# Reworking the GpSimd queue's first phases: building and reading the node-to-slot map while the src rows are gathered

A Trainium2 kernel in raw Bass, reviewed for correctness before it was run.

## The reference

~~~python
import numpy as np
import jax
import jax.numpy as jnp
def _softmax(x, axis=-1):
    return jax.nn.softmax(x, axis=axis)
def _gelu(x):
    return jax.nn.gelu(x, approximate=True)
def _silu(x):
    return jax.nn.silu(x)
def _sigmoid(x):
    return jax.nn.sigmoid(x)
def _layernorm(x, axis=-1, eps=1e-05):
    m = jnp.mean(x, axis=axis, keepdims=True)
    v = jnp.var(x, axis=axis, keepdims=True)
    return (x - m) / jnp.sqrt(v + eps)
def _scatter_add(tgt, idx, src, axis=0):
    return tgt.at[idx].add(src)
def _segment_sum(src, seg, n):
    return jax.ops.segment_sum(src, seg, n)
kernel_name = 'mk_gnn_resnorm_d4_gnn_r64_8304db'
def setup_inputs(seed: int=0):
    np.random.seed(seed)
    _w = jnp.asarray
    def _rec_inputs():
        import jax
        import jax.numpy as jnp
        _gk = jax.random.key(seed)
        x = -0.000202 + 1 * jax.random.normal(jax.random.fold_in(_gk, 1), (100000, 64), jnp.float32)
        src = jax.random.randint(jax.random.fold_in(_gk, 2), (25000,), 0, 100000, jnp.int32)
        dst = jax.random.randint(jax.random.fold_in(_gk, 3), (25000,), 0, 100000, jnp.int32)
        _o = jnp.argsort(dst, stable=True)
        src = src[_o]
        dst = dst[_o]
        edge_attr_16 = 1.36993e-05 + 0.999972 * jax.random.normal(jax.random.fold_in(_gk, 12), (25000, 16), jnp.float32)
        edge_attr_32 = -9.77346e-05 + 0.999888 * jax.random.normal(jax.random.fold_in(_gk, 13), (25000, 32), jnp.float32)
        edge_attr_4 = jax.random.uniform(jax.random.fold_in(_gk, 14), (25000, 4), jnp.float32, 0.0, 1)
        return (x, src, dst, edge_attr_16, edge_attr_32, edge_attr_4)
    x, src, dst, edge_attr_16, edge_attr_32, edge_attr_4 = _rec_inputs()
    def _L0_gnn_setup():
        import jax, jax.numpy as jnp
        import numpy as np
        N = 100000
        E = 20000
        D_IN = 64
        D_OUT = 64
        D_EDGE = 16
        NEG_SLOPE = 0.01
        key = jax.random.key(seed)
        ks = jax.random.split(key, 8)
        x = jax.random.normal(ks[0], (N, D_IN), dtype=jnp.float32)
        edge_attr = jax.random.normal(ks[1], (E, D_EDGE), dtype=jnp.float32)
        src = jax.random.randint(ks[2], (E,), 0, N, dtype=jnp.int32)
        dst = jax.random.randint(ks[3], (E,), 0, N, dtype=jnp.int32)
        W1 = jax.random.normal(ks[4], (D_OUT, D_IN + D_EDGE), dtype=jnp.float32) * (2.0 / (D_OUT + D_IN + D_EDGE)) ** 0.5
        W2 = jax.random.normal(ks[5], (D_OUT, D_IN), dtype=jnp.float32) * (2.0 / (D_OUT + D_IN)) ** 0.5
        attn = jax.random.normal(ks[6], (D_OUT + D_IN,), dtype=jnp.float32) * (2.0 / (1 + D_OUT + D_IN)) ** 0.5
        bias = jnp.zeros((D_OUT,), dtype=jnp.float32)
        return {'x': x, 'edge_attr': edge_attr, 'src': src, 'dst': dst, 'W1': W1, 'W2': W2, 'attn': attn, 'bias': bias}
    _L0_gnn_all = _L0_gnn_setup()
    _L0_gnn_in = {k: v for k, v in _L0_gnn_all.items() if k in ('W1', 'W2', 'attn', 'bias')}
    del _L0_gnn_all
    def _L1_gnn_setup():
        import jax, jax.numpy as jnp
        import numpy as np
        N, E, D = (100000, 25000, 64)
        L = 3
        EPS = 1e-05
        def _layer_norm(h, g, b):
            mu = jnp.mean(h, axis=-1, keepdims=True)
            var = jnp.var(h, axis=-1, keepdims=True)
            return (h - mu) * jax.lax.rsqrt(var + EPS) * g + b
        key = jax.random.key(seed)
        ks = jax.random.split(key, 8)
        s = 0.05
        return {'x': jax.random.normal(ks[0], (N, D), jnp.float32), 'edge_src': jax.random.randint(ks[1], (E,), 0, N, jnp.int32), 'edge_dst': jax.random.randint(ks[2], (E,), 0, N, jnp.int32), 'w_l': (jax.random.normal(ks[3], (L, D, D)) * s).astype(jnp.float32), 'b_l': jnp.zeros((L, D), jnp.float32), 'w_r': (jax.random.normal(ks[4], (L, D, D)) * s).astype(jnp.float32), 'gamma': jnp.ones((L, D), jnp.float32), 'beta': jnp.zeros((L, D), jnp.float32), 'w_res': (jax.random.normal(ks[5], (D, D)) * s).astype(jnp.float32), 'b_res': jnp.zeros((D,), jnp.float32), 'w_fc': (jax.random.normal(ks[6], (D, D)) * s).astype(jnp.float32), 'b_fc': jnp.zeros((D,), jnp.float32)}
    _L1_gnn_all = _L1_gnn_setup()
    _L1_gnn_in = {k: v for k, v in _L1_gnn_all.items() if k in ('w_l', 'b_l', 'w_r', 'gamma', 'beta', 'w_res', 'b_res', 'w_fc', 'b_fc')}
    del _L1_gnn_all
    def _L2_gnn_setup():
        import jax, jax.numpy as jnp
        import numpy as np
        N_NODES = 50000
        N_EDGES = 12500
        NODE_DIM = 64
        MSG_DIM = 64
        EDGE_DIM = 4
        ROUNDS = 2
        def gru_cell(a, h, W_ih, W_hh, b_ih, b_hh):
            gi = a @ W_ih + b_ih
            gh = h @ W_hh + b_hh
            i_r, i_z, i_n = jnp.split(gi, 3, axis=1)
            h_r, h_z, h_n = jnp.split(gh, 3, axis=1)
            r = jax.nn.sigmoid(i_r + h_r)
            z = jax.nn.sigmoid(i_z + h_z)
            n = jnp.tanh(i_n + r * h_n)
            return (1.0 - z) * n + z * h
        key = jax.random.key(seed)
        ks = jax.random.split(key, 10)
        in_dim = 2 * NODE_DIM + EDGE_DIM
        return {'hv': jax.random.normal(ks[0], (N_NODES, NODE_DIM), dtype=jnp.float32), 'he': jax.random.uniform(ks[1], (N_EDGES, EDGE_DIM), dtype=jnp.float32), 'W_msg': jax.random.normal(ks[2], (ROUNDS, in_dim, MSG_DIM), dtype=jnp.float32) * 0.05, 'b_msg': jax.random.normal(ks[3], (ROUNDS, MSG_DIM), dtype=jnp.float32) * 0.05, 'W_ih': jax.random.normal(ks[4], (ROUNDS, MSG_DIM, 3 * NODE_DIM), dtype=jnp.float32) * 0.05, 'W_hh': jax.random.normal(ks[5], (ROUNDS, NODE_DIM, 3 * NODE_DIM), dtype=jnp.float32) * 0.05, 'b_ih': jax.random.normal(ks[6], (ROUNDS, 3 * NODE_DIM), dtype=jnp.float32) * 0.05, 'b_hh': jax.random.normal(ks[7], (ROUNDS, 3 * NODE_DIM), dtype=jnp.float32) * 0.05, 'src': jax.random.randint(ks[8], (N_EDGES,), 0, N_NODES, dtype=jnp.int64) if jax.config.jax_enable_x64 else jax.random.randint(ks[8], (N_EDGES,), 0, N_NODES).astype(jnp.int32), 'dst': jax.random.randint(ks[9], (N_EDGES,), 0, N_NODES).astype(jnp.int32)}
    _L2_gnn_all = _L2_gnn_setup()
    _L2_gnn_in = {k: v for k, v in _L2_gnn_all.items() if k in ('W_msg', 'b_msg', 'W_ih', 'W_hh', 'b_ih', 'b_hh')}
    del _L2_gnn_all
    def _L3_gnn_setup():
        import jax, jax.numpy as jnp
        import numpy as np
        N_NODES = 100000
        N_EDGES = 25000
        NODE_F = 64
        EDGE_F = 32
        OUT_F = 64
        HIDDEN = 2 * OUT_F
        IN_F = 2 * NODE_F + EDGE_F
        key = jax.random.key(seed)
        ks = jax.random.split(key, 8)
        nodes = jax.random.normal(ks[0], (N_NODES, NODE_F), dtype=jnp.float32)
        edges = jax.random.normal(ks[1], (N_EDGES, EDGE_F), dtype=jnp.float32)
        senders = jax.random.randint(ks[2], (N_EDGES,), 0, N_NODES, dtype=jnp.int32)
        receivers = jax.random.randint(ks[3], (N_EDGES,), 0, N_NODES, dtype=jnp.int32)
        W1 = jax.random.normal(ks[4], (IN_F, HIDDEN), dtype=jnp.float32) / np.sqrt(IN_F)
        b1 = jnp.zeros((HIDDEN,), dtype=jnp.float32)
        W2 = jax.random.normal(ks[5], (HIDDEN, OUT_F), dtype=jnp.float32) / np.sqrt(HIDDEN)
        b2 = jnp.zeros((OUT_F,), dtype=jnp.float32)
        Wn = jax.random.normal(ks[6], (NODE_F, OUT_F), dtype=jnp.float32) / np.sqrt(NODE_F)
        bn = jnp.zeros((OUT_F,), dtype=jnp.float32)
        return {'nodes': nodes, 'edges': edges, 'senders': senders, 'receivers': receivers, 'W1': W1, 'b1': b1, 'W2': W2, 'b2': b2, 'Wn': Wn, 'bn': bn}
    _L3_gnn_all = _L3_gnn_setup()
    _L3_gnn_in = {k: v for k, v in _L3_gnn_all.items() if k in ('W1', 'b1', 'W2', 'b2', 'Wn', 'bn')}
    del _L3_gnn_all
    return {'x': x, 'src': src, 'dst': dst, 'edge_attr_16': edge_attr_16, 'edge_attr_32': edge_attr_32, 'edge_attr_4': edge_attr_4, 'L0_gnn_W1': _L0_gnn_in['W1'], 'L0_gnn_W2': _L0_gnn_in['W2'], 'L0_gnn_attn': _L0_gnn_in['attn'], 'L0_gnn_bias': _L0_gnn_in['bias'], 'L1_gnn_w_l': _L1_gnn_in['w_l'], 'L1_gnn_b_l': _L1_gnn_in['b_l'], 'L1_gnn_w_r': _L1_gnn_in['w_r'], 'L1_gnn_gamma': _L1_gnn_in['gamma'], 'L1_gnn_beta': _L1_gnn_in['beta'], 'L1_gnn_w_res': _L1_gnn_in['w_res'], 'L1_gnn_b_res': _L1_gnn_in['b_res'], 'L1_gnn_w_fc': _L1_gnn_in['w_fc'], 'L1_gnn_b_fc': _L1_gnn_in['b_fc'], 'L2_gnn_W_msg': _L2_gnn_in['W_msg'], 'L2_gnn_b_msg': _L2_gnn_in['b_msg'], 'L2_gnn_W_ih': _L2_gnn_in['W_ih'], 'L2_gnn_W_hh': _L2_gnn_in['W_hh'], 'L2_gnn_b_ih': _L2_gnn_in['b_ih'], 'L2_gnn_b_hh': _L2_gnn_in['b_hh'], 'L3_gnn_W1': _L3_gnn_in['W1'], 'L3_gnn_b1': _L3_gnn_in['b1'], 'L3_gnn_W2': _L3_gnn_in['W2'], 'L3_gnn_b2': _L3_gnn_in['b2'], 'L3_gnn_Wn': _L3_gnn_in['Wn'], 'L3_gnn_bn': _L3_gnn_in['bn']}
def reference(x, src, dst, edge_attr_16, edge_attr_32, edge_attr_4, L0_gnn_W1, L0_gnn_W2, L0_gnn_attn, L0_gnn_bias, L1_gnn_w_l, L1_gnn_b_l, L1_gnn_w_r, L1_gnn_gamma, L1_gnn_beta, L1_gnn_w_res, L1_gnn_b_res, L1_gnn_w_fc, L1_gnn_b_fc, L2_gnn_W_msg, L2_gnn_b_msg, L2_gnn_W_ih, L2_gnn_W_hh, L2_gnn_b_ih, L2_gnn_b_hh, L3_gnn_W1, L3_gnn_b1, L3_gnn_W2, L3_gnn_b2, L3_gnn_Wn, L3_gnn_bn):
    import jax
    import jax.numpy as jnp
    def _L0_gnn_ref(x, edge_attr, src, dst, W1, W2, attn, bias):
        import jax, jax.numpy as jnp
        import numpy as np
        N = 100000
        E = 20000
        D_IN = 64
        D_OUT = 64
        D_EDGE = 16
        NEG_SLOPE = 0.01
        x_t = x @ W2.T
        x_l = x[src]
        x_r = x[dst]
        f_srt = jnp.concatenate([x_l, edge_attr], axis=-1) @ W1.T
        e = jax.nn.leaky_relu(jnp.concatenate([f_srt, x_r], axis=-1), NEG_SLOPE)
        logits = e @ attn
        seg_max = jax.ops.segment_max(logits, dst, num_segments=N)
        seg_max = jnp.where(jnp.isfinite(seg_max), seg_max, 0.0)
        expd = jnp.exp(logits - seg_max[dst])
        denom = jax.ops.segment_sum(expd, dst, num_segments=N)
        alpha = expd / denom[dst]
        msgs = x_t[src] * alpha[:, None]
        h = jax.ops.segment_sum(msgs, dst, num_segments=N)
        return h + bias
    def _L1_gnn_ref(x, edge_src, edge_dst, w_l, b_l, w_r, gamma, beta, w_res, b_res, w_fc, b_fc):
        import jax, jax.numpy as jnp
        import numpy as np
        N, E, D = (100000, 25000, 64)
        L = 3
        EPS = 1e-05
        def _layer_norm(h, g, b):
            mu = jnp.mean(h, axis=-1, keepdims=True)
            var = jnp.var(h, axis=-1, keepdims=True)
            return (h - mu) * jax.lax.rsqrt(var + EPS) * g + b
        n = x.shape[0]
        deg = jax.ops.segment_sum(jnp.ones(edge_dst.shape, x.dtype), edge_dst, num_segments=n)
        inv_deg = jnp.where(deg > 0, 1.0 / jnp.maximum(deg, 1.0), 0.0)[:, None]
        for i in range(L):
            residual = x @ w_res + b_res if i == 0 else x
            agg = jax.ops.segment_sum(x[edge_src], edge_dst, num_segments=n) * inv_deg
            h = agg @ w_l[i] + b_l[i] + x @ w_r[i]
            h = jax.nn.relu(_layer_norm(h, gamma[i], beta[i]))
            x = h + residual
        return x @ w_fc + b_fc
    def _L2_gnn_ref(hv, he, W_msg, b_msg, W_ih, W_hh, b_ih, b_hh, src, dst):
        import jax, jax.numpy as jnp
        import numpy as np
        N_NODES = 50000
        N_EDGES = 12500
        NODE_DIM = 64
        MSG_DIM = 64
        EDGE_DIM = 4
        ROUNDS = 2
        def gru_cell(a, h, W_ih, W_hh, b_ih, b_hh):
            gi = a @ W_ih + b_ih
            gh = h @ W_hh + b_hh
            i_r, i_z, i_n = jnp.split(gi, 3, axis=1)
            h_r, h_z, h_n = jnp.split(gh, 3, axis=1)
            r = jax.nn.sigmoid(i_r + h_r)
            z = jax.nn.sigmoid(i_z + h_z)
            n = jnp.tanh(i_n + r * h_n)
            return (1.0 - z) * n + z * h
        N = hv.shape[0]
        src = src.astype(jnp.int32)
        dst = dst.astype(jnp.int32)
        rounds = W_msg.shape[0]
        for t in range(rounds):
            m_in = jnp.concatenate([hv[src], hv[dst], he], axis=1)
            msg = m_in @ W_msg[t] + b_msg[t]
            a = jax.ops.segment_sum(msg, dst, num_segments=N)
            hv = gru_cell(a, hv, W_ih[t], W_hh[t], b_ih[t], b_hh[t])
        return hv
    def _L3_gnn_ref(nodes, edges, senders, receivers, W1, b1, W2, b2, Wn, bn):
        import jax, jax.numpy as jnp
        import numpy as np
        N_NODES = 100000
        N_EDGES = 25000
        NODE_F = 64
        EDGE_F = 32
        OUT_F = 64
        HIDDEN = 2 * OUT_F
        IN_F = 2 * NODE_F + EDGE_F
        n_nodes = nodes.shape[0]
        sender_features = nodes[senders]
        receiver_features = nodes[receivers]
        concat = jnp.concatenate([sender_features, receiver_features, edges], axis=-1)
        h = jax.nn.relu(concat @ W1 + b1)
        messages = h @ W2 + b2
        aggregated = jax.ops.segment_sum(messages, receivers, num_segments=n_nodes)
        degree = jax.ops.segment_sum(jnp.ones((receivers.shape[0],), dtype=messages.dtype), receivers, num_segments=n_nodes)
        aggregated = aggregated / jnp.maximum(degree, 1.0)[:, None]
        new_nodes = aggregated + (nodes @ Wn + bn)
        return new_nodes
    x = _layernorm(x + _L0_gnn_ref(x, edge_attr_16, src, dst, L0_gnn_W1, L0_gnn_W2, L0_gnn_attn, L0_gnn_bias), axis=-1)
    x = _layernorm(x + _L1_gnn_ref(x, src, dst, L1_gnn_w_l, L1_gnn_b_l, L1_gnn_w_r, L1_gnn_gamma, L1_gnn_beta, L1_gnn_w_res, L1_gnn_b_res, L1_gnn_w_fc, L1_gnn_b_fc), axis=-1)
    x = _layernorm(x + _L2_gnn_ref(x, edge_attr_4, L2_gnn_W_msg, L2_gnn_b_msg, L2_gnn_W_ih, L2_gnn_W_hh, L2_gnn_b_ih, L2_gnn_b_hh, src, dst), axis=-1)
    x = _layernorm(x + _L3_gnn_ref(x, edge_attr_32, src, dst, L3_gnn_W1, L3_gnn_b1, L3_gnn_W2, L3_gnn_b2, L3_gnn_Wn, L3_gnn_bn), axis=-1)
    return x
_drawn_inputs = setup_inputs
def setup_inputs(seed=0):
    import zlib
    import numpy as np
    out = dict(_drawn_inputs(seed))
    spreads = {'L0_gnn_bias': (0.0, 0.1),
     'L1_gnn_b_l': (0.0, 0.1),
     'L1_gnn_gamma': (1.0, 0.2),
     'L1_gnn_beta': (0.0, 0.1),
     'L1_gnn_b_res': (0.0, 0.1),
     'L1_gnn_b_fc': (0.0, 0.1),
     'L3_gnn_b1': (0.0, 0.346),
     'L3_gnn_b2': (0.0, 0.278),
     'L3_gnn_bn': (0.0, 0.1)}
    factors = {'edge_attr_4': 24.072, 'L2_gnn_b_msg': 8.0, 'L2_gnn_b_hh': 4.459, 'edge_attr_16': 2.698}
    for name, (base, spread) in spreads.items():
        noise = np.random.default_rng([zlib.crc32(name.encode()), seed]).standard_normal(out[name].shape)
        drawn = base * np.exp(spread * noise) if base else spread * noise
        out[name] = jnp.asarray(drawn.astype(out[name].dtype))
    for name, factor in factors.items():
        out[name] = (out[name] * factor).astype(out[name].dtype)
    return out
~~~

## The kernel before

This version passed the check below.

Parts that the change does not touch are left out, as marked.

~~~python
from contextlib import ExitStack
import concourse.bass as bass
from concourse import mybir
F32 = mybir.dt.float32
I32 = mybir.dt.int32
ALU = mybir.AluOpType
ACT = mybir.ActivationFunctionType
P = 128
D = 64
H = 2
COLS = 512
TILE = H * COLS
Q = COLS // P
B = 4
M = 2
EPS = 1e-5
BIG = 1e30
OUTSIDE = 1 << 20
def build(nc, a, out):
    N = a["x"].shape[0]
    E = a["src"].shape[0]
    TM = -(-N // TILE)
    TE = -(-E // TILE)
    SLOTS = TE * TILE
    LAST_E = E - (TE - 1) * TILE
    LAST_P = LAST_E // Q
# ... lines 27 to 36 left out
    PHASES = [
# ... lines 38 to 50 left out
    STEP = {"src": (1, 2), "d0": (1, 1), "d1": (2, 1), "d2": (2, 1), "d3": (1, 1), "d4": (1, 1), "d5": (1, 1),
            "d6": (1, 0)}
    NODES = {ph: f"nodes_{ph}" for ph, (_, batches) in STEP.items() if batches}
# ... lines 54 to 62 left out
    NODE_INC = 4
# ... lines 64 to 75 left out
    ROUNDS = {"src": 10, "d0": 6, "d1": 3, "d2": 3, "d3": 4, "d4": 4, "d5": 5, "d6": 5, "nodes": 11}
    SCANS = [("d0", 4)] + [(f"d{k}", 1) for k in (1, 2, 3)] + [("d4", 2), ("d5", 2), ("d6", 1)]
# ... lines 78 to 83 left out
    LOADS = {"d0": 4, "d1": 3, "d2": 3, "d3": 4, "d4": 5, "d5": 6, "d6": 5}
    GATHERS = {"src": 8, "d0": 16, "d1": 8, "d2": 8, "d3": 8, "d4": 8, "d5": 8, "d6": 16}
    STORES = {"src": 6, "d0": 2, "d1": 2, "d2": 2, "d3": 2, "d4": 2, "d5": 2}
    KEEPS = {"d0": 4, "d1": 1, "d2": 1, "d3": 1, "d4": 1, "d5": 1}
    SCATTERS = {"d6": 8}
# ... lines 89 to 95 left out
    with ExitStack() as ctx:
        def sb(name, shape, dt=F32):
            return ctx.enter_context(nc.sbuf_tensor(name, shape, dt))
        def dram(name, shape, dt=F32):
            return nc.dram_tensor(name, shape, dt, kind="Internal").ap()
        def sem(name):
            return ctx.enter_context(nc.semaphore(name))
        S = {k: sem(k) for k in count}
# ... lines 104 to 130 left out
        Z, R, W = (ring(n, M, M) for n in "ZRW")
        rows2, edges, SAME, DEG, MSG = (ring(n, B) for n in ("rows2", "edges", "SAME", "DEG", "MSG"))
        IDS = ring("IDS", B, 0, COLS + 1, I32)
        XS, EF, AG, DN, DC = (ring(n, 2) for n in ("XS", "EF", "AG", "DN", "DC"))
        MX = ring("MX", 2, 0, COLS + 1)
        carry = sb("carry", [P, 1])
        def banks(name):
            b = [ctx.enter_context(nc.psum_tensor(f"{name}{b}", [P, COLS], F32)) for b in range(4)]
            return b[:2] * 2 + b[2:]
        PA, PB = banks("PA"), banks("PB")
        NT = 10
# ... lines 142 to 160 left out
        NC = 8
# ... lines 162 to 175 left out
        weight_loads = []
        def load_block(name, src, row=0, k=D):
            for h in range(H):
                weight_loads.append((wraw[h * D + row:h * D + row + k, names.index(name), h * D:h * D + src.shape[-1]],
# ... lines 180 to 218 left out
        block = ctx.enter_context(nc.Block())
        def take_turns(ph, t, edge_rounds, node_rounds, fresh, last=False):
            fours, batches = STEP[ph]
            pairs = [(t, range(0, 1))] if last else [(t + i * B, bs) for i in range(fours)
# ... lines 223 to 235 left out
            assert next(edge, "over") == "over" and next(node, "over") == "over"
        def each_step(eng, ph, edge_rounds, node_rounds=None, peel=False, fresh=lambda: None):
            size = STEP[ph][0] * B
            if peel:
# ... lines 240 to 247 left out
        def per(ph):
            return NODE_INC if is_nodes(ph) else 1
        def node_place(ph, at, per_batch):
            t, j = at
            fours, batches = next(STEP[p] for p in NODES if NODES[p] == ph)
# ... lines 253 to 267 left out
        def wait_phase(eng, ph, stage):
            k = kind(ph, stage)
            eng.wait_ge(S[k], base[ph, k] + turns[ph, k] * tiles_of[ph])
        def settle(eng):
            eng.sem_inc(passed, 1)
        def wait_loaded(eng, ph, t, b):
# ... lines 274 to 293 left out
        def _(pe):
# ... lines 295 to 305 left out
            mm(PB[2][:, 0:P], wat["w2"], centre[:, :], start=True, stop=True)
            mm(PB[2][:, P:P + NC], centre[:, :], bias[:, 0:NC], start=True, stop=True).then_inc(prep_pe, 1)
            pe.wait_ge(prep_dve, 2)
            def turn_in(ph, t, b, src, bank, order, stage):
                for q in range(Q):
                    o = bank[b][:, q * P:(q + 1) * P] if order == "any" else bank[b][:, q::Q]
# ... lines 312 to 320 left out
            def variance(ph, t, bs, l):
                for b in bs:
                    wait(pe, ph, f"squared{l}", t, b)
                    mm(PB[b][:, :], mean_block[:, :], R[b][:, :], start=True, stop=True)\
                        .then_inc(sem_of(ph, "variance"), per(ph))
            def product(ph, t, bs, bank, pairs, stage, waits):
                for b in bs:
                    for w in waits:
# ... lines 329 to 331 left out
                    last.then_inc(sem_of(ph, stage), per(ph))
            def norm_of(ph, t, bs, l, pairs, waits):
                product(ph, t, bs, PA, pairs, f"centred{l}", waits)
                variance(ph, t, bs, l)
            def sage_layer(ph, t, bs, i, waits, mean):
                st = X if i == 0 else Y
                pairs = [(wc[f"wr{i}"], st)] + ([(wc[f"wl{i}"], AG)] if mean else [])
                norm_of(ph, t, bs, 1 + i, pairs, waits + (["mean"] if mean else []))
                if i == 0:
                    product(ph, t, bs, PB, [(wat["wres"], X)], "residual_mm", ["logvar1"])
# ... lines 342 to 470 left out
            def d6(t, bs):
# ... lines 472 to 483 left out
                for b in bs:
                    wait(pe, "d6", "hidden_relu0", t, b)
                    mm(PA[b][0:D, :], w3o[:, :], Z[b][:, :], start=True, stop=True)
                    wait(pe, "d6", "hidden_relu1", t, b)
                    mm(PA[b][D:P, :], w3o[:, :], W[b][:, :], start=True, stop=True).then_inc(S["message"], 1)
                yield
                norm_of("d6", t, bs, 6, [(wc["wn"], X), (centre[:, :], AG)], ["mean"])
# ... lines 491 to 495 left out
        def _(act):
            fn = nc.scalar.activation
            def per_tile(ph, t, bs, stage, waits, op):
                for b in bs:
                    for w in waits:
# ... lines 501 to 503 left out
            def log_exp_tables():
                if not tables["log_exp"]:
                    nc.scalar.preload_act_table_set("natural_log_exp_and_others")
                tables["log_exp"] = True
            def norm_of(ph, t, bs, l, bias_id=None):
                log_exp_tables()
                c = norm_bias[l if bias_id is None else bias_id]
# ... lines 511 to 526 left out
            def rows_out(ph, t, bs, level, k):
                for b in bs:
# ... lines 529 to 532 left out
                    wait_stored(act, ph, t, b, k)
                    fn(rows_o[b][:, :], PB[b][:, :], ACT.Copy).then_inc(sem_of(ph, "rows_out"), per(ph))
            act.wait_ge(zeroed, 1)
            for to, from_ in weight_loads[1::2]:
                nc.scalar.dma_start(to, from_).then_inc(weights_in, 16)
            act.wait_ge(prep_dve, 3)
            def chain(ph, t, bs, saving):
# ... lines 540 to 577 left out
            def d0(t, bs):
# ... lines 579 to 592 left out
                for b in bs:
                    wait_scans(act, "d0", t, b, 3)
                    wait(act, "d0", "logits", t, b)
                    fn(W[b][:, :], DN[b][:, :], ACT.Ln).then_inc(S["log_den"], 1)
                per_tile("d0", t, bs, "inv_den", ["log_den"],
                         lambda b: fn(W[b][:, :], W[b][:, :], ACT.Exp, scale=-1.0))
                yield
# ... lines 600 to 617 left out
            def gru_phase(ph, r):
                def rounds(t, bs):
                    yield
                    per_tile(ph, t, bs, "message_in", ["message"], lambda b: fn(MSG[b][:, :], PA[b][:, :], ACT.Copy))
                    yield
                    gates(ph, t, bs, r, True)
                    yield
                    if r == 1:
# ... lines 626 to 632 left out
            def d6(t, bs):
                edge_inputs("d6", t, bs, Y)
                yield
                for h, (bank, hid) in enumerate(((PA, Z), (PB, W))):
                    per_tile("d6", t, bs, f"hidden_relu{h}", ["hidden_mm"],
                             lambda b: fn(hid[b][:, :], bank[b][:, :], ACT.Relu, bias=b1col[:, :]))
                yield
# ... lines 640 to 643 left out
                yield
            each_step(act, "d6", d6, peel=True, fresh=fresh)
        @block.vector
        def _(dve):
# ... lines 648 to 656 left out
            dve.wait_ge(id_steps, 1)
            v.tensor_scalar(mean_block[:, :], ones_block[:, :], 1.0 / D, None, ALU.mult).then_inc(id_steps, 1)
            dve.wait_ge(id_steps, 2)
            dve.wait_ge(zeroed, 2)
            v.tensor_tensor(centre[:, :], ident[:, :], mean_block[:, :], ALU.subtract).then_inc(consts, 1)
            dve.wait_ge(weights_in, 16 * n_weight_dmas)
            v.tensor_scalar(att_f[:, :], ones_block[:, :], bcol["att_f"], None, ALU.mult)
            v.tensor_scalar(att_r[:, :], ones_block[:, :], bcol["att_r"], None, ALU.mult)
            i = cols.index("b3")
            v.tensor_tensor(bias[:, i:i + 1], bcol["bn"], bcol["b2"], ALU.add)
            for r in range(2):
                for k, g in enumerate("rz"):
                    v.tensor_tensor(gate_b[:, 2 * r + k:2 * r + k + 1], bcol[f"ih_{g}{r}"], bcol[f"hh_{g}{r}"], ALU.add)
            dve.wait_ge(prep_pe, 1)
# ... lines 671 to 685 left out
            last.then_inc(prep_dve, 1)
            g = lambda n: ids[n][:, :]
            dve.wait_ge(ids_in, 16 * n_id_loads)
            dve.wait_ge(iota_done, 1)
            v.tensor_tensor(idf[:, :], g("dst_of"), g("dst_next"), ALU.is_equal)
            v.tensor_scalar(g("dst_row"), g("dst_of"), 0.0, None, ALU.max).then_inc(ids_ready, 1)
            dve.wait_ge(ids_ready, 1)
            v.scalar_tensor_tensor(g("put_row"), idf[:, :], float(OUTSIDE), g("dst_of"), ALU.mult, ALU.add)\
                .then_inc(ids_ready, 1)
            def norm_of(ph, t, bs, l, dst, bias_id=None):
                c = norm_bias[l if bias_id is None else bias_id]
                for b in bs:
                    wait(dve, ph, f"rstd{l}", t, b)
# ... lines 699 to 744 left out
            def chain(ph, t, bs):
# ... lines 746 to 753 left out
                for r in range(2):
                    gates(ph, t, bs, r, False)
                    if r == 1:
                        sum_x(ph, t, bs)
# ... lines 758 to 764 left out
            def nodes_of(ph):
                return lambda t: chain(NODES[ph], t, range(B, B + M))
            each_step(dve, "src", lambda t, bs: chain("src", t, bs), nodes_of("src"))
            def scan(ph, t, b, k, dst, decay, data, op0=ALU.mult, op1=ALU.add, shift=0):
                scans = scan_base[ph][1]
                last = COLS - 1 + shift
                for h in range(H):
                    r, other = slice(h * D, h * D + D), slice((1 - h) * D, (1 - h) * D + D)
                    from_ = dst[(b - 1) % B] if h == 0 else dst[b]
                    n = scan_place(ph, t, b, k) + h
                    dve.wait_ge(scanned, t * (2 * scans) + (n + 1))
                    v.tensor_copy(carry[r, :], from_[other, last:last + 1]).then_inc(carried, 1)
                    dve.wait_ge(carried, t * (2 * scans) + (n + 1))
                    v.tensor_tensor_scan(dst[b][r, shift:shift + COLS], decay[b][r, :], data(b)[r, :], carry[r, :],
                                         op0, op1).then_inc(scanned, 1)
            def d0(t, bs):
                ph = "d0"
                for b in bs:
                    wait_loaded(dve, ph, t, b)
                    if not (isinstance(t, int) and t == 0):
                        dve.wait_ge(kept[b], t * (4 * KEEPS[ph]) + 1)
                    v.tensor_tensor(SAME[b][:, :], IDS[b][:, 0:COLS], IDS[b][:, 1:COLS + 1], ALU.is_equal)\
                        .then_inc(S["same"], 1)
                yield
                for b in bs:
                    wait(dve, ph, "hidden_mm", t, b)
                    wait(dve, ph, "x_in", t, b)
                    v.tensor_scalar(Z[b][:, :], PA[b][:, :], 0.01, None, ALU.mult).then_inc(S["small_slope"], 1)
                    v.scalar_tensor_tensor(W[b][:, :], X[b][:, :], 0.01, X[b][:, :], ALU.mult, ALU.max)
                    wait(dve, ph, "small_slope", t, b)
# ... lines 795 to 798 left out
                for b in bs:
# ... lines 800 to 803 left out
                    for h in range(H):
                        r, other = slice(h * D, h * D + D), slice((1 - h) * D, (1 - h) * D + D)
                        from_ = MX[(b - 1) % B] if h == 0 else MX[b]
                        last = v.tensor_copy(MX[b][r, 0:1], from_[other, COLS:COLS + 1])
                    last.then_inc(S["max_before"], 1)
                    v.tensor_tensor(R[b][:, :], PB[b][:, :], MX[b][:, 1:COLS + 1], ALU.subtract)\
# ... lines 810 to 813 left out
                    wait(dve, ph, "max_step", t, b)
                    v.tensor_scalar(DC[b][:, :], DC[b][:, :], 0.0, None, ALU.min).then_inc(S["max_shift"], 1)
                    scan(ph, t, b, 1, DEG, SAME, lambda b: ones)
                yield
# ... lines 818 to 834 left out
            each_step(dve, "d0", d0, nodes_of("d0"))
            dve.wait_ge(map_copied, 1 + 2 * TE)
            v.tensor_scalar(idf[:, :], g("src_map"), 0.0, None, ALU.is_equal)
            v.tensor_scalar(idf2[:, :], g("slot1"), float(SLOTS), None, ALU.add).then_inc(ids_ready, 1)
            dve.wait_ge(ids_ready, 3)
            v.tensor_tensor(idf2[:, :], idf2[:, :], idf[:, :], ALU.mult).then_inc(ids_ready, 1)
            dve.wait_ge(ids_ready, 4)
            v.scalar_tensor_tensor(g("src_slot"), g("src_map"), -1.0, idf2[:, :], ALU.add, ALU.add)
            v.tensor_scalar(g("dst_slot"), g("dst_map"), -1.0, 0.0, ALU.add, ALU.max).then_inc(ids_ready, 1)
            def gather_scan(ph, t, bs, invert):
                for b in bs:
# ... lines 846 to 851 left out
            AGS = DN
            def sage_phase(ph, i):
                def rounds(t, bs):
                    gather_scan(ph, t, bs, True)
                    yield
                    sage_layer(ph, t, bs, i)
# ... lines 858 to 865 left out
            def gru_phase(ph, r):
                st = X if r == 0 else Y
                def rounds(t, bs):
# ... lines 869 to 877 left out
                    yield
                    gates(ph, t, bs, r, True)
                    if r == 1:
                        sum_x(ph, t, bs)
# ... lines 882 to 907 left out
        def _(sp):
            dma = nc.sync.dma_start
            FW = TE * 8 + 1
            sp.wait_ge(fills, 3)
            dma(dst_pad.rearrange("(p c) -> p c", p=P), fill[:, 0, :]).then_inc(pad_filled, 16)
            dma(src_pad.rearrange("(p c) -> p c", p=P), fill[:, 1, 0:FW - 1]).then_inc(pad_filled, 16)
            dma(node_slot.rearrange("(p c) o -> p (c o)", p=80), zero_map[:, :]).then_inc(map_zero, 16)
            sp.wait_ge(zeroed, 1)
            for to, from_ in weight_loads[::2]:
                dma(to, from_).then_inc(weights_in, 16)
            def node_rows(first, m):
                if isinstance(first, int):
                    first = min(first + m * TILE, N - TILE)
                    return bass.ds(first, TILE)
                return bass.ds(first + m * TILE, TILE)
            def first_node(ph, at):
                return node_place(ph, at, M * TILE)
            def is_last(ph, at):
                return isinstance(at[0], int) and first_node(ph, at) == (TM - M) * TILE
            def load_nodes(first):
                for m in range(M):
                    dma(rows[B + m][:, :], a["x"][node_rows(first, m), :].rearrange("(p j) f -> p (j f)", p=P))\
                        .then_inc(loaded[B + m], 16)
            load_nodes(0)
            sp.wait_ge(pad_filled, 32)
            dma(dst_pad[1:1 + E].rearrange("(a c) -> a c", a=8), a["dst"].rearrange("(a c) -> a c", a=8))\
                .then_inc(pad_put, 16)
            dma(src_pad[0:E].rearrange("(a c) -> a c", a=8), a["src"].rearrange("(a c) -> a c", a=8))\
                .then_inc(pad_put, 16)
            sp.wait_ge(pad_put, 32)
            for name, src, off in (("dst_of", dst_pad, 1), ("dst_next", dst_pad, 2), ("src_of", src_pad, 0)):
                v = src[off:off + SLOTS].rearrange("(g h p q) -> h p g q", h=H, p=P, q=Q)
                for h in range(H):
                    dma(ids[name][:, :].rearrange("p (g h q) -> p g h q", h=H, q=Q)[:, :, h, :], v[h]).then_inc(ids_in, 16)
            dma(ids["src_rows"][:, :].rearrange("p (g j) -> p g j", j=8),
                src_pad[0:SLOTS].rearrange("(g p j) -> p g j", p=P, j=8)).then_inc(ids_in, 16)
            def next_nodes(ph, at):
                ph = NODES[ph]
                if not is_last(ph, at):
                    wait(sp, ph, "turned_in", at, B + M - 1)
                    settle(sp)
                    load_nodes(first_node(ph, (at[0], at[1] + 1)))
            def store_nodes(ph, at):
                ph = NODES[ph]
                for m in range(M):
                    b = B + m
                    wait(sp, ph, "rows_out7", at, b)
                    settle(sp)
                    if is_last(ph, at) and m == M - 1:
                        for c in range(M):
                            sp.wait_ge(stored[B + c], 16 * (TM // M - (c == m)) + 1)
                    dma(out[node_rows(first_node(ph, at), m), :].rearrange("(p j) f -> p (j f)", p=P), rows_o[b][:, :])\
                        .then_inc(stored[b], 16)
            def each_step_of_sp(ph, load, store, ready, stores_before):
                ready()
                load(0, range(0, 2))
                if stores_before is not None:
                    store_nodes(stores_before, (TE - 1, 0))
                fours, batches = STEP[ph]
                def step(t):
                    for i in range(fours):
                        at = t + i * B
                        load(at, range(2, B))
                        if i == 0 and batches:
                            next_nodes(ph, (t, 0))
                        store(at, range(0, 2))
                        if batches == 2:
                            store_nodes(ph, (t, 0))
                            next_nodes(ph, (t, 1))
                        last = isinstance(at, int) and at == TE - 1 - B
                        load(at + B, range(0, 1 if last else 2))
                        store(at, range(2, B))
                    if batches:
                        store_nodes(ph, (t, batches - 1))
                with sp.Fori(0, TE - 2 * fours * B, fours * B) as t:
                    step(t)
                step(TE - 1 - fours * B)
# ... lines 985 to 987 left out
            def tile_rows(n):
                return bass.ds(n * P, P)
            def store_level(ph, t, b, level, order):
                wait(sp, ph, f"rows_out{level}", t, b)
                settle(sp)
                if order == "any":
                    to = table[level][bass.ds((t + b) * TILE + SLOTS, TILE), :]
                    dma(to.rearrange("(p j) f -> p (j f)", p=P), rows_o[b][:, :]).then_inc(stored[b], 16)
                else:
                    for h in range(H):
                        to = table[level][bass.ds((t + b) * TILE + h * COLS, COLS), :]
                        dma(to.rearrange("(p q) f -> p q f", q=Q),
                            rows_o[b][:, :].rearrange("p (q h f) -> p q h f", h=H, q=Q)[:, :, h, :]).then_inc(stored[b], 16)
            def src_stores(t, bs):
                for level in range(1, 7):
                    for b in bs:
                        store_level("src", t, b, level, "any")
            each_step_of_sp("src", lambda t, bs: None, src_stores, lambda: None, None)
            def load_edges(t, b, attr):
                w = attr.shape[1]
                to = edges[b][:, :].rearrange("p (q h f) -> p q h f", h=H, q=Q)
                short = isinstance(t, int) and t + b == TE - 1
                for h in range(H):
                    if short:
                        from_ = attr[(TE - 1) * TILE:E, :].rearrange("(p q) f -> p q f", q=Q)
                        dma(to[0:LAST_P, :, h, 0:w], from_).then_inc(loaded[b], 16)
                    else:
                        from_ = attr[bass.ds((t + b) * TILE + h * COLS, COLS), :].rearrange("(p q) f -> p q f", q=Q)
                        dma(to[:, :, h, 0:w], from_).then_inc(loaded[b], 16)
            def load_d0(t, bs):
                for b in bs:
                    wait_before(sp, "d0", "turned_out1", t, b)
                    settle(sp)
                    for h in range(H):
                        ids_of = dst_pad[bass.ds((t + b) * TILE + h * COLS, COLS + 1)]
                        dma(IDS[b][h * D:h * D + D, :],
                            ids_of.rearrange("(o c) -> o c", o=1).to_broadcast([D, COLS + 1])).then_inc(loaded[b], 16)
                    load_edges(t, b, a["edge_attr_16"])
            def store_d0(t, bs):
                for b in bs:
                    for what, buf, stage in ((same_d, SAME, "same"), (degree_d, DEG, "inv_degree"),
                                             (inv_degree_d, MSG, "inv_degree"), (state[1], X, "normed0")):
                        wait(sp, "d0", stage, t, b)
                        settle(sp)
                        dma(what[tile_rows(t + b), :], buf[b][:, :]).then_inc(kept[b], 16)
                    store_level("d0", t, b, 1, "edge")
            wait_phase(sp, "src", "turned_out6")
            sp.wait_ge(prep_dve, 3)
            each_step_of_sp("d0", load_d0, store_d0, lambda: None, "src")
            def phase(ph, ready, loads, attr, level, keep):
                after = {2: "added0", 3: "added1", 4: "normed4", 5: "hidden0", 6: "normed5"}.get(level)
                def load(t, bs):
                    for b in bs:
                        wait_before(sp, ph, f"turned_out{level}", t, b)
                        settle(sp)
                        if keep is not None:
                            sp.wait_ge(kept[b], t * (4 * KEEPS[ph]) + (1 + before(KEEPS, ph, b)))
                            settle(sp)
                        for from_, buf in loads:
                            dma(buf[b][:, :], from_[tile_rows(t + b), :]).then_inc(loaded[b], 16)
                        if attr is not None:
                            load_edges(t, b, attr)
                def store(t, bs):
                    if keep is not None:
                        for b in bs:
                            wait(sp, ph, after, t, b)
                            settle(sp)
                            dma(state[level][tile_rows(t + b), :], keep[b][:, :]).then_inc(kept[b], 16)
                            store_level(ph, t, b, level, "edge")
                each_step_of_sp(ph, load, store, lambda: phase_over(*ready), ready[0])
            def phase_over(ph, level):
                wait_phase(sp, ph, f"turned_out{level}")
                for b in range(B):
                    sp.wait_ge(kept[b], 1 + before(KEEPS, ph, b) + 16 * KEEPS[ph] * slot_uses(ph, b))
            phase("d1", ("d0", 1), [(state[1], X), (same_d, SAME), (inv_degree_d, DEG)], None, 2, Y)
            phase("d2", ("d1", 2), [(state[2], Y), (same_d, SAME), (inv_degree_d, DEG)], None, 3, Y)
            phase("d3", ("d2", 3), [(state[1], X), (state[3], Y), (same_d, SAME), (inv_degree_d, DEG)], None, 4, X)
            phase("d4", ("d3", 4), [(state[4], X), (same_d, SAME), (degree_d, DEG)], a["edge_attr_4"], 5, Y)
            phase("d5", ("d4", 5), [(state[4], X), (state[5], Y), (same_d, SAME), (degree_d, DEG)],
                  a["edge_attr_4"], 6, X)
            phase("d6", ("d5", 6), [(state[6], X), (same_d, SAME), (inv_degree_d, DEG)], a["edge_attr_32"], 7, None)
            for b in range(B):
                sp.wait_ge(stored[b], before(STORES, "d6", b) + 1)
            for b in range(B, B + M):
                sp.wait_ge(stored[b], 16 * (TM // M) + 1)
        @block.gpsimd
        def _(gp):
            g = nc.gpsimd
            for s in kept + stored + [map_copied, scanned]:
                gp.sem_inc(s, 1)
            g.memset(fill[:, 0, :], -1).then_inc(fills, 1)
            g.memset(fill[:, 1, :], 0).then_inc(fills, 1)
            g.memset(zero_map[:, :], 0).then_inc(fills, 1)
            g.memset(wraw[:, :, :], 0.0)
            g.memset(bias[:, :], 0.0)
            g.memset(w3e[:, :], 0.0).then_inc(zeroed, 1)
            g.memset(ident[:, :], 0.0).then_inc(ident_zero, 1)
            gp.wait_ge(ident_zero, 1)
            g.affine_select(out=ident[:, :], in_=ident[:, :], compare_op=ALU.not_equal, fill=1.0, base=0,
                            pattern=[[-1, P]], channel_multiplier=1).then_inc(zeroed, 1)
            g.iota(ids["slot1"][:, :], [[TILE, TE], [COLS, H], [1, Q]], base=1, channel_multiplier=Q)\
                .then_inc(iota_done, 1)
            def stage_ids(t, b, per_tile, done, pairs):
                settle(gp)
                for to, name in pairs:
                    g.tensor_copy(to, ids[name][:, bass.ds((t + b) * 8, 8)]).then_inc(staged, 1)
                gp.wait_ge(staged, t * per_tile + done)
                settle(gp)
            def at(idx, k):
                return bass.IndirectOffsetOnAxis(ap=idx[:, k:k + 1], axis=0)
            def each_batch(body, peel=False):
                if peel:
                    body(0, B)
                with gp.Fori(B if peel else 0, TE - B, B) as t:
                    body(t, B)
                body(TE - 1, 1)
            gp.wait_ge(ids_ready, 2)
            gp.wait_ge(map_zero, 16)
            def put_tile(t, b):
                if not (isinstance(t, int) and t == 0):
                    gp.wait_ge(map_put[b], t * (4 * 8))
                stage_ids(t, b, 3, 3 * (b + 1), [(mi[b][:, 0:8], "put_row"), (gv[b][:, 0:8], "slot1")])
                for k in range(8):
                    g.indirect_dma_start(node_slot, at(mi[b], k), gv[b][:, k:k + 1], None,
                                         bounds_check=N - 1, oob_is_err=False).then_inc(map_put[b], 16)
            def get_tile(t, b):
                gp.wait_ge(map_copied, t * 2 + 1)
                stage_ids(t, b, 4, 3 * TE + 4 * (b + 1), [(mi[b][:, 0:8], "src_of"), (mi[b][:, 8:16], "dst_row")])
                for k in range(16):
                    g.indirect_dma_start(gv[b][:, k:k + 1], None, node_slot, at(mi[b], k))\
                        .then_inc(map_got[b], 16)
            def gather_tile(ph, sources, t, b, per_tile, done):
                if not (isinstance(t, int) and ph == "src" and t == 0):
                    gp.wait_ge(gathered[b], t * (4 * GATHERS[ph]) + before(GATHERS, ph, b))
                    if ph == "src":
                        gp.wait_ge(S["turned_in"], t + (b // 2 * 2 - B + b % 2 + 1))
                    else:
                        wait_before(gp, ph, "turned_in", t, b)
                stage_ids(t, b, per_tile, done, [(gi[b][:, 8 * k:8 * k + 8], s[0]) for k, s in enumerate(sources)])
                for k, (name, from_, to, order) in enumerate(sources):
                    for j in range(8):
                        c = j if order == "any" else (j % Q) * H + j // Q
                        g.indirect_dma_start(to[b][:, c * D:c * D + D], None, from_, at(gi[b], 8 * k + j))\
                            .then_inc(gathered[b], 16)
            def src_step(t, nb):
                for b in range(nb):
                    gather_tile("src", [("src_rows", a["x"], rows, "any")], t, b, 3, 3 * b + 1)
                    put_tile(t, b)
            each_batch(src_step, peel=True)
            for b in range(B):
                gp.wait_ge(map_put[b], 16 * 8 * slot_uses("src", b))
            def d0_step(t, nb):
                for b in range(nb):
                    gather_tile("d0", [("src_of", a["x"], rows, "edge"), ("dst_row", a["x"], rows2, "edge")], t, b,
                                4, 3 * TE + 4 * b + 2)
                    get_tile(t, b)
                for b in range(nb):
                    gp.wait_ge(map_got[b], t * (4 * 16) + 16 * 16)
                    settle(gp)
                    for k, name in enumerate(("src_map", "dst_map")):
                        g.tensor_copy(ids[name][:, bass.ds((t + b) * 8, 8)], gv[b][:, 8 * k:8 * k + 8])\
                            .then_inc(map_copied, 1)
            wait_phase(gp, "src", "turned_in")
            each_batch(d0_step)
            gp.wait_ge(ids_ready, 5)
            def table_ready(level, ph):
                for b in range(B):
                    gp.wait_ge(stored[b], before(STORES, ph, b) + 16 * STORES[ph] * slot_uses(ph, b) + 1)
            for k in range(1, 6):
                def step(t, nb):
                    for b in range(nb):
                        gather_tile(f"d{k}", [("src_slot", table[k], rows, "edge")], t, b, 1, (6 + k) * TE + b + 1)
                table_ready(k, f"d{k - 1}")
                each_batch(step)
            table_ready(6, "d5")
            sources = [("src_slot", table[6], rows, "edge"), ("dst_slot", table[6], rows2, "edge")]
            PER = 3
            def last_gather(t, b, n):
                gp.wait_ge(gathered[b], t * (4 * GATHERS["d6"]) + (before(GATHERS, "d6", b)))
                wait_before(gp, "d6", "turned_in", t, b)
                for k, (name, from_, to, order) in enumerate(sources):
                    g.tensor_copy(gi[b][:, 8 * k:8 * k + 8], ids[name][:, bass.ds((t + b) * 8, 8)]).then_inc(staged, 1)
                gp.wait_ge(staged, n)
                settle(gp)
                for k, (name, from_, to, order) in enumerate(sources):
                    for j in range(8):
                        c = (j % Q) * H + j // Q
                        g.indirect_dma_start(to[b][:, c * D:c * D + D], None, from_, at(gi[b], 8 * k + j))\
                            .then_inc(gathered[b], 16)
            def last_scatter(t, b, n):
                if not (isinstance(t, int) and t == 0):
                    gp.wait_ge(scattered[b], t * (4 * 8))
                g.tensor_copy(gv[b][:, 0:8], ids["put_row"][:, bass.ds((t + b) * 8, 8)]).then_inc(staged, 1)
                gp.wait_ge(staged, n)
                wait(gp, "d6", "rows_out7", t, b)
                settle(gp)
                for j in range(8):
                    c = (j % Q) * H + j // Q
                    g.indirect_dma_start(out, at(gv[b], j), rows_o[b][:, c * D:c * D + D], None,
                                         bounds_check=N - 1, oob_is_err=False).then_inc(scattered[b], 16)
            s0 = 12 * TE
            full = TE - 1
            for b in range(B):
                last_gather(0, b, s0 + 2 * (b + 1))
            s0 += 2 * B
            for b in range(B, B + M):
                gp.wait_ge(stored[b], 16 * (TM // M) + 1)
            def last_batch(t):
                for b in range(B):
                    last_gather(t + B, b, t * PER + (s0 + 2 * (b + 1)))
                for b in range(B):
                    last_scatter(t, b, t * PER + (s0 + 2 * B + b + 1))
            last_batch(0)
            with gp.Fori(B, full - 2 * B + 1, B) as t:
                last_batch(t)
            s0 += PER * (full - B)
            rem = TE - full
            for b in range(rem):
                last_gather(full, b, s0 + 2 * (b + 1))
            for b in range(B):
                last_scatter(full - B, b, s0 + 2 * rem + b + 1)
            for b in range(rem):
                last_scatter(full, b, s0 + 2 * rem + B + b + 1)
            for b in range(B):
                gp.wait_ge(scattered[b], 16 * 8 * slot_uses("d6", b))
def kernel(**inputs):
    import numpy as np
    import concourse.bacc as bacc
    from concourse.bass_utils import run_bass_kernel_spmd
    nc = bacc.Bacc("TRN2", target_bir_lowering=False, num_devices=1)
    arrays = {name: np.ascontiguousarray(x) for name, x in inputs.items()}
    aps = {name: nc.dram_tensor(f"in_{name}", x.shape, mybir.dt.from_np(x.dtype), kind="ExternalInput").ap()
           for name, x in arrays.items()}
    out = nc.dram_tensor("out", arrays["x"].shape, mybir.dt.from_np(arrays["x"].dtype), kind="ExternalOutput").ap()
    build(nc, aps, out)
    result = run_bass_kernel_spmd(nc, [{f"in_{name}": x for name, x in arrays.items()}], core_ids=[0])
    return result.results[0]["out"]
~~~

## The change

The map from node to edge slot used to be built during the src phase and read back during d0, where the reads competed with d0's own gathers. The change puts two map tiles per src tile in the first half of the src phase and reads two per src tile in the second half. d0 then only gathers rows, at two staged copies per tile. The index helper is renamed `column_of`, and the `staged`, `map_put`, `map_got` and `map_copied` counts are rewritten for the new order.

~~~diff
--- before.py
+++ after.py
@@ -1086,68 +1086,87 @@
             g.affine_select(out=ident[:, :], in_=ident[:, :], compare_op=ALU.not_equal, fill=1.0, base=0,
                             pattern=[[-1, P]], channel_multiplier=1).then_inc(zeroed, 1)
             g.iota(ids["slot1"][:, :], [[TILE, TE], [COLS, H], [1, Q]], base=1, channel_multiplier=Q)\
                 .then_inc(iota_done, 1)
-            def stage_ids(t, b, per_tile, done, pairs):
+            def stage_ids(at, b, t, per_tile, done, pairs):
                 settle(gp)
                 for to, name in pairs:
-                    g.tensor_copy(to, ids[name][:, bass.ds((t + b) * 8, 8)]).then_inc(staged, 1)
+                    g.tensor_copy(to, ids[name][:, bass.ds((at + b) * 8, 8)]).then_inc(staged, 1)
                 gp.wait_ge(staged, t * per_tile + done)
                 settle(gp)
-            def at(idx, k):
+            def column_of(idx, k):
                 return bass.IndirectOffsetOnAxis(ap=idx[:, k:k + 1], axis=0)
-            def each_batch(body, peel=False):
-                if peel:
-                    body(0, B)
-                with gp.Fori(B if peel else 0, TE - B, B) as t:
+            def each_batch(body):
+                with gp.Fori(0, TE - B, B) as t:
                     body(t, B)
                 body(TE - 1, 1)
-            gp.wait_ge(ids_ready, 2)
-            gp.wait_ge(map_zero, 16)
-            def put_tile(t, b):
-                if not (isinstance(t, int) and t == 0):
-                    gp.wait_ge(map_put[b], t * (4 * 8))
-                stage_ids(t, b, 3, 3 * (b + 1), [(mi[b][:, 0:8], "put_row"), (gv[b][:, 0:8], "slot1")])
+            def put_tile(at, j, staged_then):
+                b = j % B
+                if not (isinstance(at, int) and at + j < B):
+                    gp.wait_ge(map_put[b], at * (16 * 8 // B) + 16 * 8 * (j // B))
+                stage_ids(at, j, *staged_then, [(mi[b][:, 0:8], "put_row"), (gv[b][:, 0:8], "slot1")])
                 for k in range(8):
-                    g.indirect_dma_start(node_slot, at(mi[b], k), gv[b][:, k:k + 1], None,
+                    g.indirect_dma_start(node_slot, column_of(mi[b], k), gv[b][:, k:k + 1], None,
                                          bounds_check=N - 1, oob_is_err=False).then_inc(map_put[b], 16)
-            def get_tile(t, b):
-                gp.wait_ge(map_copied, t * 2 + 1)
-                stage_ids(t, b, 4, 3 * TE + 4 * (b + 1), [(mi[b][:, 0:8], "src_of"), (mi[b][:, 8:16], "dst_row")])
+            def get_tile(at, j, staged_then):
+                b = j % B
+                gp.wait_ge(map_copied, at * 2 + (2 * B * (j // B) + 1))
+                stage_ids(at, j, *staged_then, [(mi[b][:, 0:8], "src_of"), (mi[b][:, 8:16], "dst_row")])
                 for k in range(16):
-                    g.indirect_dma_start(gv[b][:, k:k + 1], None, node_slot, at(mi[b], k))\
+                    g.indirect_dma_start(gv[b][:, k:k + 1], None, node_slot, column_of(mi[b], k))\
                         .then_inc(map_got[b], 16)
+            def copy_tile(at, j):
+                b = j % B
+                gp.wait_ge(map_got[b], at * (16 * 16 // B) + 16 * 16 * (j // B + 1))
+                settle(gp)
+                for k, name in enumerate(("src_map", "dst_map")):
+                    g.tensor_copy(ids[name][:, bass.ds((at + j) * 8, 8)], gv[b][:, 8 * k:8 * k + 8])\
+                        .then_inc(map_copied, 1)
             def gather_tile(ph, sources, t, b, per_tile, done):
                 if not (isinstance(t, int) and ph == "src" and t == 0):
                     gp.wait_ge(gathered[b], t * (4 * GATHERS[ph]) + before(GATHERS, ph, b))
                     if ph == "src":
                         gp.wait_ge(S["turned_in"], t + (b // 2 * 2 - B + b % 2 + 1))
                     else:
                         wait_before(gp, ph, "turned_in", t, b)
-                stage_ids(t, b, per_tile, done, [(gi[b][:, 8 * k:8 * k + 8], s[0]) for k, s in enumerate(sources)])
+                stage_ids(t, b, t, per_tile, done, [(gi[b][:, 8 * k:8 * k + 8], s[0]) for k, s in enumerate(sources)])
                 for k, (name, from_, to, order) in enumerate(sources):
                     for j in range(8):
                         c = j if order == "any" else (j % Q) * H + j // Q
-                        g.indirect_dma_start(to[b][:, c * D:c * D + D], None, from_, at(gi[b], 8 * k + j))\
+                        g.indirect_dma_start(to[b][:, c * D:c * D + D], None, from_, column_of(gi[b], 8 * k + j))\
                             .then_inc(gathered[b], 16)
-            def src_step(t, nb):
-                for b in range(nb):
-                    gather_tile("src", [("src_rows", a["x"], rows, "any")], t, b, 3, 3 * b + 1)
-                    put_tile(t, b)
-            each_batch(src_step, peel=True)
+            HALF = (TE - 1) // 2
+            def src_tile(t, b, done):
+                gather_tile("src", [("src_rows", a["x"], rows, "any")], t, b, 5, done)
+            def put_step(t):
+                for b in range(B):
+                    src_tile(t, b, 5 * b + 1)
+                    for j in (2 * b, 2 * b + 1):
+                        put_tile(t * 2, j, (t, 5, 5 * b + 1 + 2 * (j % 2 + 1)))
+            def get_step(t):
+                for b in range(B):
+                    src_tile(t, b, 5 * b + 3)
+                    for j in (2 * b, 2 * b + 1):
+                        get_tile(t * 2 - 2 * HALF, j, (t, 5, 5 * b + 3 + 2 * (j % 2 + 1)))
+                    if b % 2 == 1:
+                        for j in range(2 * b - 2, 2 * b + 2):
+                            copy_tile(t * 2 - 2 * HALF, j)
+            assert HALF % B == 0
+            put_step(0)
+            with gp.Fori(B, HALF - B + 1, B) as t:
+                put_step(t)
+            put_tile(2 * HALF, 0, (HALF, 5, 2))
             for b in range(B):
                 gp.wait_ge(map_put[b], 16 * 8 * slot_uses("src", b))
+            with gp.Fori(HALF, TE - B, B) as t:
+                get_step(t)
+            src_tile(TE - 1, 0, 3)
+            get_tile(TE - 1, 0, (TE - 1, 5, 5))
+            copy_tile(TE - 1, 0)
             def d0_step(t, nb):
                 for b in range(nb):
                     gather_tile("d0", [("src_of", a["x"], rows, "edge"), ("dst_row", a["x"], rows2, "edge")], t, b,
-                                4, 3 * TE + 4 * b + 2)
-                    get_tile(t, b)
-                for b in range(nb):
-                    gp.wait_ge(map_got[b], t * (4 * 16) + 16 * 16)
-                    settle(gp)
-                    for k, name in enumerate(("src_map", "dst_map")):
-                        g.tensor_copy(ids[name][:, bass.ds((t + b) * 8, 8)], gv[b][:, 8 * k:8 * k + 8])\
-                            .then_inc(map_copied, 1)
+                                2, 5 * TE + 2 * (b + 1))
             wait_phase(gp, "src", "turned_in")
             each_batch(d0_step)
             gp.wait_ge(ids_ready, 5)
             def table_ready(level, ph):
@@ -1171,9 +1190,9 @@
                 settle(gp)
                 for k, (name, from_, to, order) in enumerate(sources):
                     for j in range(8):
                         c = (j % Q) * H + j // Q
-                        g.indirect_dma_start(to[b][:, c * D:c * D + D], None, from_, at(gi[b], 8 * k + j))\
+                        g.indirect_dma_start(to[b][:, c * D:c * D + D], None, from_, column_of(gi[b], 8 * k + j))\
                             .then_inc(gathered[b], 16)
             def last_scatter(t, b, n):
                 if not (isinstance(t, int) and t == 0):
                     gp.wait_ge(scattered[b], t * (4 * 8))
@@ -1182,9 +1201,9 @@
                 wait(gp, "d6", "rows_out7", t, b)
                 settle(gp)
                 for j in range(8):
                     c = (j % Q) * H + j // Q
-                    g.indirect_dma_start(out, at(gv[b], j), rows_o[b][:, c * D:c * D + D], None,
+                    g.indirect_dma_start(out, column_of(gv[b], j), rows_o[b][:, c * D:c * D + D], None,
                                          bounds_check=N - 1, oob_is_err=False).then_inc(scattered[b], 16)
             s0 = 12 * TE
             full = TE - 1
             for b in range(B):
~~~

## The check

The check is the build for the chip, then a run in the instruction-level simulator with its race detector on. The run must end, and the outputs must be finite and agree with the reference within bounds. The ways it can end:

A. it passes
B. a data race: two accesses to the same memory (SBUF, PSUM or DRAM) that nothing orders, a PSUM bank conflict among them
C. a semaphore race: a wait that different increments can meet, or an increment or clear that is not ordered with a wait and can change what the wait sees
D. deadlock or hang: instructions wait on each other for ever, whether the build finds the cycle, the simulator stops, or the run times out
E. NaN or inf turns up in an output or on the way
F. wrong values: finite, but they differ from the reference by more than the check allows
G. a read of memory that was never written or still holds another tile's data, or an access out of bounds
H. the build refuses the kernel: no space, an operand or instruction that the hardware rules do not allow, or a check of the builder such as low-precision accumulation
I. the chip stops the program with an error

## The review, before the run

Numbers used: N = 100000, E = 25000, TE = 25, B = 4, HALF = 12.

**Start of the map and gather work (least trusted).** The old text had `gp.wait_ge(ids_ready, 2)` and `gp.wait_ge(map_zero, 16)` before `put_tile`. Both lines are deleted, and no added line brings them back. The next wait on `ids_ready` is `gp.wait_ge(ids_ready, 5)`, after d0.

`ids_ready >= 2` ordered GpSimd after DVE's `put_row` and `dst_row`. Through DVE's `wait_ge(ids_in, ...)`, it also ordered GpSimd after the DMAs that fill `src_rows`, `src_of` and `dst_of`.

Now `put_step(0)` follows `g.iota` directly. `gather_tile("src", ..., 0, 0)` skips its waits because `t` is the integer 0. `settle` only increments `passed`, and the wait on `staged` covers only GpSimd's own copies. So `g.tensor_copy(to, ids[name]...)` reads `src_rows` with nothing ordering it after the load.

**Timing of that read.**
- SP passes `sp.wait_ge(zeroed, 1)` only after GpSimd's memset of `w3e`.
- SP then issues its half of the weight loads and two node loads, waits on `pad_filled`, does the `pad_put` DMAs, waits for 32, and only then starts the id loads. `src_rows` is the last of them.
- The Trainium skill's DMA page gives about 2 µs fixed per DMA. The `pad_put` round trip and the id loads follow each other, so the ids arrive at least 4 µs after `zeroed`.
- GpSimd has only an ident memset, one `affine_select` and a 200-element iota in that time, probably about 1 µs.

The copy therefore takes never-written fill into `gi[0]`. The gather from `a["x"]` then uses it, and the fill read as an int32 is not a legal row. An out-of-bounds gather is the expected first symptom.

If the run survives that, the later id DMA into `src_rows` is unordered with the copy. The `put_row` reads are unordered with DVE. The scatter into `node_slot` is unordered with the `map_zero` fill.

**`staged`.** Safe.
- Three put steps give 60; the lone put makes 62, matching `(HALF, 5, 2)`.
- Get steps start at 5t+2: the gather waits for 5b+3 and the two gets for 5b+5 and 5b+7.
- The tail waits are 123 and 125 = 5·TE. d0 adds 2 per tile up to 175 = 7·TE, which d1 expects.

**`map_put`.** Safe. For tile at+j the wait is at·32 + 128·(j//4), exactly the slot's earlier uses. The last tile, 24, waits for 768 = 6·128. The drain uses 7 uses for slot 0 and 6 for the others, so every put lands before the first get and before `mi`/`gv` are reused.

**`map_got` and `map_copied`.** Safe. Each get adds 256, and `copy_tile` waits for at·64 + 256·(j//4+1). Tiles j = 0..3 are copied after b = 1, before j = 4 reuses slot 0, and that reuse waits for 2·at+9. The final count is 1+50, as DVE expects.

**Trips.** Safe. Puts run at t = 0, 4, 8 and gets at 12, 16, 20, covering tiles 0 to 23; tile 24 is handled alone in both. The largest index is 2·20−24+7 = 23, column 191 of the 200 that 25 tiles need.

**src gathers.** Their slot and `turned_in` waits keep the same expressions over the same tiles. d0 keeps its `wait_phase`. No new cross-engine cycle appears, so a hang is unlikely.

**Layout and numerics.** Dtypes, gather order and column choice are unchanged.

The counting is sound; the entry to the phase is not. The doubt is which report comes first. By the timeline, the bad read and its gather precede the id load that would complete a race. If the simulator tolerates the garbage row, the race detector reports instead.

Chances: A 2%, B 38%, C 1%, D 1%, E 3%, F 1%, G 51%, H 1%, I 2%.

Forecast: G

## The result

The version read memory that it had not written, or went out of bounds.

~~~text
RuntimeError: Attempt to read data for sbuf tensor src_rows (id: 101) accessed memory that's uninitialized
~~~

## The repair

A later version passed the same check. Against the failing version:

~~~diff
--- before.py
+++ after.py
@@ -1145,18 +1145,20 @@
             def get_step(t):
                 for b in range(B):
                     src_tile(t, b, 5 * b + 3)
                     for j in (2 * b, 2 * b + 1):
                         get_tile(t * 2 - 2 * HALF, j, (t, 5, 5 * b + 3 + 2 * (j % 2 + 1)))
                     if b % 2 == 1:
                         for j in range(2 * b - 2, 2 * b + 2):
                             copy_tile(t * 2 - 2 * HALF, j)
             assert HALF % B == 0
+            gp.wait_ge(ids_ready, 2)
+            gp.wait_ge(map_zero, 16)
             put_step(0)
             with gp.Fori(B, HALF - B + 1, B) as t:
                 put_step(t)
             put_tile(2 * HALF, 0, (HALF, 5, 2))
             for b in range(B):
                 gp.wait_ge(map_put[b], 16 * 8 * slot_uses("src", b))
             with gp.Fori(HALF, TE - B, B) as t:
                 get_step(t)
             src_tile(TE - 1, 0, 3)
~~~

## Why

**The fault.** The rewrite deleted these two lines, which stood before the first GpSimd work of the src phase:

`gp.wait_ge(ids_ready, 2)`
`gp.wait_ge(map_zero, 16)`

No added line replaced them. The next wait on `ids_ready` is `gp.wait_ge(ids_ready, 5)`, after d0.

**What the first wait guaranteed.** SP fills `src_rows` with a DMA that increments `ids_in`. DVE runs `dve.wait_ge(ids_in, 16 * n_id_loads)`. It then writes `dst_row` and `put_row`, and each of the two writes increments `ids_ready`. A value of 2 on `ids_ready` therefore means that the id loads have landed and that both derived tables are written. GpSimd had no other link to the id loads before its first copy of `src_rows`.

**How the message comes about.**
1. After `g.iota(...)`, GpSimd reaches `put_step(0)`, which calls `src_tile(0, 0, 1)`, which calls `gather_tile`. The condition `not (isinstance(t, int) and ph == "src" and t == 0)` is false, so the gather waits are skipped.
2. `stage_ids` calls `settle`, which only increments `passed`, and then copies `ids["src_rows"]` into `gi[0]`. The wait on `staged` comes after the copy and counts only GpSimd's own copies.
3. SP meanwhile has a longer chain. It waits for `zeroed`, issues its share of the weight loads and two node loads, waits for `pad_filled`, puts the edge ids into the padded arrays, waits for `pad_put`, and issues the `src_rows` load last of the id loads.
4. GpSimd arrives first. The simulator stops with `Attempt to read data for sbuf tensor src_rows (id: 101) accessed memory that's uninitialized`.

The message names the tensor, not the instruction. In the printed code the staging copy is the only reader of `src_rows`, and `b = 0` of `put_step(0)` is the first to run it.

**The repair.** It restores both waits directly before `put_step(0)`. The definitions above that point emit no instructions, so this is the same place in the queue as before.

- `gp.wait_ge(ids_ready, 2)` removes the reported fault. It also orders the copies of `put_row`, `src_of` and `dst_row`. DVE waits on `iota_done` before it writes `ids_ready`, so `slot1` is covered too. This restores a true dependency and does not merely silence the checker.
- `gp.wait_ge(map_zero, 16)` has no part in this message. It keeps the scatters into `node_slot` behind the DMA that fills that array with zeros.

The new counts for `staged`, `map_put`, `map_got` and `map_copied` are unchanged between the failing and the passing version. They were not the cause.

**What is not settled.** No run shows `ids_ready` restored without `map_zero`. Whether the race detector would then object to `node_slot` is not run.

## On a chip

Yes, it could do harm: if the copy runs before the load there too, it reads bytes that the kernel has not yet written, the staged row numbers would be arbitrary, and the gather from `a["x"]` would use them. It could fetch unrelated rows. This rests on the code; no chip run is shown.

## The review in hindsight

The forecast was right. The deciding step was reading the deleted lines as well as the added ones: "Both lines are deleted, and no added line brings them back." The review then followed `ids_ready` back through DVE to `ids_in`, and checked that neither `settle` nor the wait on `staged` could take its place.

There is one real flaw. The review said "An out-of-bounds gather is the expected first symptom." The run stopped one step earlier, when the staging copy read `src_rows`; the simulator did not let the fill reach `gi[0]`. The review had already identified that copy as a read of never-written memory, so it could have named it as the stopping point.

The choice of G over B rested partly on a duration, "probably about 1 µs", that nothing shown supports. The firmer ground was the order of events: after `zeroed`, SP still has to issue the `pad_put` DMAs and wait for them before the id loads even start.

## What to carry to other kernels

When a change reorders or rewrites a phase, list every wait in the removed lines and find where each dependency is now held. A wait at the entry of a phase may be an engine's only link to a table that other queues fill. A semaphore that counts an engine's own copies says nothing about whether their source was loaded. Check the first trip in particular, since its reuse waits are often skipped.
